# A change to a kernel

A Trainium2 kernel in raw Bass. Each change is traced through the code before it is run; then its result is given, and at the end why.

## The inputs

From the reference program:

~~~python
kernel_name = 'mk_perceiver_d2_seqx_r4_f7acd6'
~~~

The reference program's inputs, by name, type and shape:

~~~text
x: float32 [2, 256, 256]
ctx_1024: float32 [2, 4096, 256]
L0_xattn_Wq: float32 [256, 256]
L0_xattn_bq: float32 [256]
L0_xattn_Wk: float32 [256, 256]
L0_xattn_bk: float32 [256]
L0_attn_Wq: float32 [256, 256]
L0_attn_bq: float32 [256]
L0_attn_Wk: float32 [256, 256]
L0_attn_bk: float32 [256]
L0_attn_Wv: float32 [256, 256]
L0_attn_bv: float32 [256]
L0_attn_Wo: float32 [256, 256]
L0_attn_bo: float32 [256]
L0_attn_beta: float32 [1]
L0_ffn_cn_w1: float32 [256, 256]
L0_ffn_cn_b1: float32 [256]
L0_ffn_cn_w2: float32 [256, 128]
L0_ffn_cn_b2: float32 [128]
L0_ffn_cn_w3: float32 [128, 64]
L0_ffn_cn_b3: float32 [64]
L0_ffn_cn_w4: float32 [64, 1]
L0_ffn_cn_b4: float32 [1]
L0_ffn_gc_w1: float32 [256, 128]
L0_ffn_gc_b1: float32 [128]
L0_ffn_gc_w2: float32 [128, 64]
L0_ffn_gc_b2: float32 [64]
L0_ffn_gc_w3: float32 [64, 1]
L0_ffn_gc_b3: float32 [1]
L0_ffn_adaptive_range: float32 [1]
L1_xattn_Wq: float32 [256, 256]
L1_xattn_bq: float32 [256]
L1_xattn_Wk: float32 [256, 256]
L1_xattn_bk: float32 [256]
L1_xattn_Wv: float32 [256, 256]
L1_xattn_bv: float32 [256]
L1_attn_Q: float32 [16, 64, 256]
L1_attn_K: float32 [16, 64, 256]
L1_attn_VO: float32 [16, 256, 256]
L1_ffn_in_proj_w: float32 [768, 256]
L1_ffn_in_proj_b: float32 [768]
L1_ffn_out_proj_w: float32 [256, 256]
L1_ffn_out_proj_b: float32 [256]
L1_ffn_ln1_g: float32 [256]
L1_ffn_ln1_b: float32 [256]
L1_ffn_ln2_g: float32 [256]
L1_ffn_ln2_b: float32 [256]
L1_ffn_wg: float32 [256, 8]
L1_ffn_w1: float32 [8, 256, 1024]
L1_ffn_b1: float32 [8, 1024]
L1_ffn_w2: float32 [8, 1024, 256]
L1_ffn_b2: float32 [8, 256]
~~~

## The kernel

This version passes the check below. Parts that the changes do not touch are left out, as marked.

~~~python
from contextlib import ExitStack
from itertools import chain
import math
import numpy as np
import concourse.bass as bass
from concourse import mybir
ALU = mybir.AluOpType
ACT = mybir.ActivationFunctionType
AX = mybir.AxisListType
F32 = mybir.dt.float32
F16 = mybir.dt.float16
U32 = mybir.dt.uint32
P = 128
B, SEQ, D = 2, 256, 256
N = B * SEQ
NT = N // P
DC = D // P
KV = 4096
CH = 512
NCH = KV // CH
KT = CH // P
NG = B * NCH
NU = NT
NJ = NU * NCH
SRING = 12
AHEAD = 3
EPS = 1e-5
SHIFT = 10 * math.log(2.0)
SCALES = (1.0 / 32, 1.0 / 16)
H2, D2 = 64, 4
H5, R5 = 16, 64
H6, HD6 = 4, 64
E6, FF, CAP = 8, 1024, 64
FC = FF // P
CYCLES = 3
COLS = ["x_bq0", "x_bq1", "x_bk0", "x_bk1", "y_bq0", "y_bq1", "y_bk0", "y_bk1", "cn_b1_0", "cn_b1_1", "cn_b2",
        "cn_b3", "cn_b4", "gc_b1", "gc_b2", "gc_b3", "beta", "ar", "sgn0", "sgn1", "neghalf"]
COL = {n: i for i, n in enumerate(COLS)}
NORMS = [("x", 0), ("x", 1), ("a", 0), ("f", 0), ("y", 0), ("a", 1), ("f", 1), ("y", 1), ("l", 0), ("l", 1), ("m", 0),
         ("m", 1)]
LA_WAIT = 4
NORM = {n: i for i, n in enumerate(NORMS)}
def steps_of(order):
    return [(kind, u, c) for kind, u, c0, c1 in order for c in range(c0, c1)]
ORDER = steps_of([step for u in range(0, NU, 2) for step in (
    ("S", u, 0, 8), ("S", u + 1, 0, 4), ("A", u, 0, 4), ("S", u + 1, 4, 8), ("A", u, 4, 8), ("A", u + 1, 0, 8))])
PREP_AT = [g - 1 if g < NCH else NCH + 3 * (g - NCH) for g in range(1, NG)]
SIDE_AT = ([4, 5, 6, 8, 9] + [31 + i for i in range(16)] + [47 + (5 * i) // 6 for i in range(22)], [i * 32 // 38 for i in range(38)])
def side_banks(what):
    return (4, 5, 7) if what == "x" else (2, 3, 7)
def ahead(order, i, n):
    j = i + n
    return order[j][1:] if 0 <= j < len(order) and order[j][0] == "A" else None
def finishes(order, i, n):
    j = i - n
    return order[j][1] if 0 <= j < len(order) and order[j][0] == "A" and order[j][2] == NCH - 1 else None
def build(nc, x, ctx, consts, cols, w_x, w_a, w_ao, b_a, w_f1, w_f2, w_f3, w_f4, w_g1, w_g2, w_g3, w_y, w_yv, b_yv,
          w_l, w_vo, w_in, w_out, rows6, w_gate, w_e1, b_e1, w_e2, b_e2, consts6, out):
    with ExitStack() as stack:
        def sb(name, shape, dt=F32):
            return stack.enter_context(nc.sbuf_tensor(name, shape, dt))
        sems = {}
        def s(name):
            if name not in sems:
                sems[name] = stack.enter_context(nc.semaphore(name))
            return sems[name]
        ps = stack.enter_context(nc.psum_tensor("ps", [P, 8, 512], F32))
        def bank(i, **dims):
            return ps[:, i, :] if not dims else ps[:, i, :].rearrange("p (a b) -> p a b", **dims)
        ctx_nat = sb("ctx_nat", [P, B * KV // P * D])
        ctx_tr = sb("ctx_tr", [P, DC * B * KV])
        arena = sb("arena", [P, 8192])
        work = sb("work", [P, 4096])
        wts = sb("wts", [P, 4224])
        X = sb("X", [P, NT, D])
        pth = sb("pth", [P, 2, CH], F16)
        ptl = sb("ptl", [P, 2, CH], F16)
        qtl = sb("qtl", [P, 2, DC, N], F16)
        const = sb("const", [P, 3, P])
        ident, tri, tris = const[:, 0, :], const[:, 1, :], const[:, 2, :]
        ones = sb("ones", [P, P])
        col = sb("col", [P, len(COLS)])
        w41 = sb("w41", [64, 2])
        bst = sb("bst", [P, 2, 6])
        mv = sb("mv", [P, 2, 2])
        rstd = sb("rstd", [P, 2])
        mx = sb("mx", [P, NU, NCH])
        ls = sb("ls", [P, NU, NCH])
        small = sb("small", [P, 64])
        rq, rqs, mrow, negb, ebias, lsum, rl = (small[:, 4 * i:4 * i + 4] for i in range(7))
        tg, cA, cB, cA7, g1s, g2s, becol, b4h, b3h = (small[:, 28 + i:29 + i] for i in range(9))
        gsum = small[:, 37:39]
        CN = ctx_nat[:, :].bitcast(F16).rearrange("p (t h d) -> p t h d", h=2, d=D)
        CT = ctx_tr[:, :].bitcast(F16).rearrange("p (c h k) -> p c h k", c=DC, h=2)
        S = arena[:, 0:SRING * CH].rearrange("p (n k) -> p n k", n=SRING)
        stage = work[:, 0:2048].rearrange("p (r t d) -> p r t d", r=2, d=D)
        xn = work[:, 2048:2560].rearrange("p (t d) -> p t d", d=D)
        xnT = work[:, 2560:3072].rearrange("p (c n) -> p c n", c=DC)
        qT = work[:, 3072:3584].rearrange("p (c n) -> p c n", c=DC)
        ident16 = work[:, 3584:3648].bitcast(F16)
        on = work[:, 3584:3840]
        onT = work[:, 3840:4096].rearrange("p (c n) -> p c n", c=DC)
        wa = arena[:, 6144:7680].rearrange("p (c n) -> p c n", c=DC)
        wao = arena[:, 7680:8192].rearrange("p (c n) -> p c n", c=DC)
        F2 = work[:, 0:2048].rearrange("p (t f) -> p t f", t=2)
        qk2 = [work[:, 3072:3584], work[:, 2048:2560]]
        v2 = work[:, 3584:4096].rearrange("p (t d) -> p t d", t=2)
        t2 = work[:, 2560:3072]
        s2 = sb("s2", [P, P])
        h1, h2, h3 = work[:, 0:512].rearrange("p (c n) -> p c n", c=2), work[:, 512:768], work[0:64, 768:1024]
        th, cpl, tw = work[:, 1024:1280], work[:, 1280:1536], work[:, 1536:2048].rearrange("p (c n) -> p c n", c=2)
        def cut(a, shape, **dims):
            n = int(np.prod(shape))
            ap = wts[0:P, a:a + n]
            return ap if len(shape) == 1 else ap.rearrange("p (c n) -> p c n", c=shape[0])
        wx = wts[:, 0:1024].rearrange("p (w c n) -> p w c n", w=2, c=DC)
        ba = wts[:, 1024:2048]
        wyv = cut(2048, (DC, D))
        byv = wts[:, 2560:2816]
        wf1 = cut(2816, (DC, D))
        wf2 = cut(3328, (DC, P))
        wf3 = wts[:, 3584:3648]
        wf4 = wts[0:64, 3648:3776]
        wg1 = cut(3776, (DC, P))
        wg2 = wts[:, 4032:4096]
        wg3 = wts[0:64, 4096:4224]
        wl = ctx_nat[:, 0:4096].rearrange("p (j c n) -> p j c n", j=H5 // 2, c=DC)
        QL5 = ctx_tr[:, 0:4096].bitcast(F16).rearrange("p (h j n) -> p h j n", h=2, j=H5 // 2)
        KL5 = ctx_tr[:, 4096:12288].bitcast(F16).rearrange("p (h j e n) -> p h j e n", h=2, j=H5 // 2, e=2)
        xl5 = ctx_tr[:, 12288:13312].bitcast(F16).rearrange("p (h t d) -> p h t d", h=2, t=NT)
        xT5 = ctx_tr[:, 13312:14336].rearrange("p (c n) -> p c n", c=DC)
        P5 = ctx_tr[:, 14336:15360].rearrange("p (r t u) -> p r t u", r=2, t=2)
        oT5 = ctx_tr[:, 15360:16384].rearrange("p (r c n) -> p r c n", r=2, c=DC)
        vo = arena[:, :].rearrange("p (h c n) -> p h c n", h=H5, c=DC)
        nb5, l5 = small[:, 40:44].rearrange("p (r t) -> p r t", r=2), small[:, 44:48].rearrange("p (r t) -> p r t", r=2)
        tail, rest = ctx_tr[:, 12288:16384], arena[:, 4096:8192]
        w1 = ctx_nat[:, :].rearrange("p (e c f) -> p e c f", e=E6, c=DC)
        w2 = [ctx_tr[:, 2048 * e:2048 * e + 2048] if e < 6 else arena[:, 2048 * (e - 6):2048 * (e - 5)] for e in range(E6)]
        w2 = [w.rearrange("p (f n) -> p f n", f=FC) for w in w2]
        w6i = work[:, 0:1536].rearrange("p (c n) -> p c n", c=DC)
# ... lines 141 to 154 left out
        ST = rest[:, 2048:4096].rearrange("p (g n) -> p g n", g=E6 // 2)
# ... lines 156 to 170 left out
        NLN = len(NORMS)
        block = stack.enter_context(nc.Block())
        @block.sync
        def _(sp):
            sp.dma_start(X[:, :, :], x_tiles).then_inc(s("x_in"), 16)
            sp.dma_start(const[:, :, :], consts).then_inc(s("const_in"), 16)
            sp.dma_start(col[:, :], cols).then_inc(s("const_in"), 16)
            sp.dma_start(wx, w_x).then_inc(s("wx_in"), 16)
            for g in range(NG):
                if g >= 2:
                    sp.wait_ge(s("ctx_hi"), g - 1)
                    sp.wait_ge(s("ctx_lo"), g - 1)
                sp.dma_start(stage[:, g % 2], ctx_tiles[g]).then_inc(s("ctx_in%d" % (g % 2)), 16)
                if g == 3:
                    sp.dma_start(wa, w_a).then_inc(s("wa_in"), 16)
                    sp.dma_start(wao, w_ao).then_inc(s("wa_in"), 16)
                    sp.dma_start(ba, b_a.partition_broadcast(P)).then_inc(s("wa_in"), 16)
                if g == 6:
                    for dst, src in ((wf1, w_f1), (wf2, w_f2), (wf3, w_f3), (wg1, w_g1),
                                     (wg2, w_g2), (w41[:, 0:1], w_f4), (w41[:, 1:2], w_g3)):
                        sp.dma_start(dst, src).then_inc(s("wf_in"), 16)
            sp.wait_ge(s("px_qt"), 2)
            sp.dma_start(wx, w_y).then_inc(s("wx_in"), 16)
            sp.dma_start(wyv, w_yv).then_inc(s("wyv_in"), 16)
            sp.dma_start(byv, b_yv.partition_broadcast(P)).then_inc(s("wyv_in"), 16)
            sp.wait_ge(s("av"), NJ + 2 * NCH)
            for j in range(4):
                sp.dma_start(wl[:, 2 * j:2 * j + 2], w_l[:, 2 * j:2 * j + 2]).then_inc(s("wl_in%d" % j), 16)
            load_w1 = lambda e: sp.dma_start(w1[:, e], w_e1[e].rearrange("(c p) f -> p c f", p=P)).then_inc(s("w1_in%d" % e), 16)
            load_w2 = lambda e: sp.dma_start(w2[e], w_e2[e].rearrange("(f p) d -> p f d", p=P)).then_inc(s("w2_in%d" % e), 16)
            load_w1(2)
            load_w1(3)
            sp.wait_ge(s("pt"), 2 * NJ)
            for q in range(4):
                hs = slice(4 * q, 4 * q + 4)
                sp.dma_start(vo[:, hs], w_vo[hs].rearrange("h (c p) n -> p h c n", p=P)).then_inc(s("vo_in%d" % q), 16)
            sp.wait_ge(s("av"), 2 * NJ)
            for e in range(4, E6):
                load_w1(e)
            for dst, src in ((w6i, w_in), (w6o, w_out), (wgt, w_gate), (b1c, b_e1), (r6, rows6.partition_broadcast(P))):
                sp.dma_start(dst, src).then_inc(s("w6_in"), 16)
            for e in range(E6):
                sp.dma_start(b2r[64 * (e % 2):64 * (e % 2) + 64, e // 2, :], b_e2[e].partition_broadcast(64)).then_inc(s("w6_in"), 16)
            sp.wait_ge(s("l_proj"), H5 // 2)
            sp.dma_start(work[:, 3072:3600], consts6).then_inc(s("w6_in"), 16)
            load_w1(0)
            load_w1(1)
            sp.wait_ge(s("l_vo"), H5)
            load_w2(6)
            load_w2(7)
            sp.wait_ge(s("l_pv"), 2 * H5)
            for e in range(6):
                load_w2(e)
            sp.wait_ge(s("x_final"), 1)
            sp.dma_start(out_tiles, X[:, :, :]).then_inc(s("stored"), 16)
            sp.wait_ge(s("stored"), 16)
        @block.tensor
        def _(pe):
            def turn_norm(what, b):
                k = NORM[what, b]
                pe.wait_ge(s("xn"), k + 1)
                if k == 0:
                    pe.wait_ge(s("const_in"), 32)
                for c in range(DC):
                    for t in range(2):
                        mm = pe.transpose(ps[:, side_banks(what)[0], (c * 2 + t) * P:(c * 2 + t + 1) * P],
                                          xn[:, t, c * P:(c + 1) * P], ident)
                mm.then_inc(s("xn_turned"), 1)
# ... lines 239 to 265 left out
            def linear_attention(b):
# ... lines 267 to 271 left out
                pe.wait_ge(s("wa_in"), 48)
                lhs = lambda t, c: xnT[:, c, t * P:(t + 1) * P]
                for t in range(2):
                    for c in range(DC):
# ... lines 276 to 284 left out
                for t in range(2):
                    pe.wait_ge(s("a_F"), 2 * b + t + 1)
                    if t:
                        pe.wait_ge(s("a_o"), 2 * b + 1)
                    for i, (o, f) in enumerate(((ps[:, 2, :], lambda r: F2[:, r, 0:512]), (ps[:, 3, :], lambda r: F2[:, r, 512:1024]),
                                                (ps[:, 7, 0:D], lambda r: qk2[r][:, D:2 * D]))):
                        if t:
                            pe.matmul(o, ones[:, :], f(0), start=True, stop=False)
# ... lines 293 to 358 left out
            def side(b):
                yield from linear_attention(b)
                yield from feed_forward(b)
                yield from project("y", b)
            def prep(g):
                pe.wait_ge(s("ctx_hi"), g + 1)
                pe.wait_ge(s("ctx_lo"), g + 1)
                if g >= 1:
                    pe.wait_ge(s("ctT_hi"), g)
                    pe.wait_ge(s("ctT_lo"), g)
                for h in range(2):
                    to = ps[:, 2 + h, :].bitcast(F16).rearrange("p (c k) -> p c k", c=DC)
                    for t in range(KT):
                        for c in range(DC):
                            mm = pe.transpose(to[:, c, t * P:(t + 1) * P], CN[:, g * KT + t, h, c * P:(c + 1) * P],
                                              ident16[:, :])
                mm.then_inc(s("ctT_ps"), 1)
            def scores(L, u, c):
# ... lines 377 to 381 left out
                    pe.wait_ge(s("ctT_hi"), b * NCH + c + 1)
                    pe.wait_ge(s("ctT_lo"), b * NCH + c + 1)
                if n >= 2:
                    pe.wait_ge(s("score_copied"), n - 1)
                k0 = b * KV + c * CH
                for i, (qh, kh) in enumerate(((0, 0), (0, 1), (1, 0))):
                    for d in range(DC):
                        mm = pe.matmul(ps[:, n % 2, :], qtl[:, qh, d, u * P:(u + 1) * P], CT[:, d, kh, k0:k0 + CH],
                                       start=(i == 0 and d == 0), stop=(i == 2 and d == DC - 1))
                mm.then_inc(s("score"), 1)
            def turn(L, u, c):
                j = L * NJ + u * NCH + c
                pe.wait_ge(s("exp"), j + 1)
                if j >= 2:
                    pe.wait_ge(s("pt_hi"), j - 1)
                    pe.wait_ge(s("pt_lo"), j - 1)
                else:
                    pe.wait_ge(s("qt_lo"), B)
                for i in range(KT):
                    mm = pe.transpose(ps[:, 4 + j % 2, i * P:(i + 1) * P], S[:, (j) % SRING, i * P:(i + 1) * P], ident)
                mm.then_inc(s("pt"), 1)
            def values(L, u, c):
                j = L * NJ + u * NCH + c
                pe.wait_ge(s("pt_lo"), j + 1)
                if c == 0 and L * NU + u >= 1:
                    pe.wait_ge(s("acc_free"), L * NU + u)
                for i in range(KT):
                    t = (u // 2) * (KV // P) + c * KT + i
                    pe.matmul(ps[:, 6, :], pth[:, j % 2, i * P:(i + 1) * P], CN[:, t].rearrange("p h d -> p (h d)"),
                              start=(c == 0 and i == 0), stop=False, skip_group_check=True)
                    mm = pe.matmul(ps[:, 6, 0:D], ptl[:, j % 2, i * P:(i + 1) * P], CN[:, t, 0, :],
                                   start=False, stop=(c == NCH - 1 and i == KT - 1), skip_group_check=True)
                mm.then_inc(s("av"), 1)
            def finish_turn(u):
                pe.wait_ge(s("y_on"), u + 1)
                for c in range(DC):
                    mm = pe.transpose(ps[:, 6, c * P:(c + 1) * P], on[:, c * P:(c + 1) * P], ident)
                mm.then_inc(s("y_onT_ps"), 1)
            def finish_v(u):
                pe.wait_ge(s("y_onT"), u + 1)
                pe.wait_ge(s("wyv_in"), 32)
                for c in range(DC):
                    mm = pe.matmul(ps[:, 6, D:2 * D], onT[:, c, :], wyv[:, c, :], start=(c == 0), stop=(c == DC - 1))
                mm.then_inc(s("y_v"), 1)
            def attend(L, side_of):
                order = ORDER
                if L == 0:
                    prep(0)
                for i, (kind, u, c) in enumerate(order):
                    if L == 0 and i in PREP_AT:
                        prep(PREP_AT.index(i) + 1)
                    if ahead(order, i, 1):
                        turn(L, *ahead(order, i, 1))
                    if L == 1 and finishes(order, i, 1) is not None and kind == "S":
                        finish_turn(finishes(order, i, 1))
                    if L == 1 and finishes(order, i, 2) is not None and order[i - 1][0] == "S":
                        finish_v(finishes(order, i, 2))
                    if kind == "S":
                        scores(L, u, c)
                    else:
                        values(L, u, c)
                    if L == 1 and finishes(order, i, 0) is not None and (i + 1 == len(order) or order[i + 1][0] == "A"):
                        finish_turn(u)
                        finish_v(u)
                    for _ in range(SIDE_AT[L].count(i)):
                        next(side_of, None)
                for _ in side_of:
                    pass
            def low_rank_attention():
                for b in range(B):
                    turn_norm("l", b)
                pe.wait_ge(s("xnT"), NORM["l", 1] + 1)
                for j in range(H5 // 2):
                    pe.wait_ge(s("wl_in%d" % (j // 2)), 16)
                    if j >= 2:
                        pe.wait_ge(s("l_lo"), j - 1)
                    for i in range(2):
                        for c in range(DC):
                            mm = pe.matmul(ps[:, 2 * (j % 2) + i, :], wl[:, j, c, i * P:(i + 1) * P], xT5[:, c, :],
                                           start=(c == 0), stop=(c == DC - 1))
                    mm.then_inc(s("l_proj"), 1)
                def scores5(i):
                    h, b = i // 2, i % 2
                    if i >= 2:
                        pe.wait_ge(s("l_exp"), 2 * (i - 1))
                    for t in range(2):
                        for n, (qh, kh) in enumerate(((0, 0), (0, 1), (1, 0))):
                            mm = pe.matmul(ps[:, i % 2, t * SEQ:(t + 1) * SEQ],
                                           QL5[:, qh, h // 2, b * SEQ + t * P:b * SEQ + (t + 1) * P],
                                           KL5[:, kh, h // 2, h % 2, b * SEQ:(b + 1) * SEQ], start=(n == 0), stop=(n == 2))
                    mm.then_inc(s("l_score"), 1)
                def turn5(i):
                    pe.wait_ge(s("l_norm"), i + 1)
                    if i >= 2:
                        pe.wait_ge(s("l_pt_lo"), i - 1)
                    for u in range(2):
                        for t in range(2):
                            mm = pe.transpose(ps[:, 2 + i % 2, (2 * u + t) * P:(2 * u + t + 1) * P],
                                              P5[:, i % 2, t, u * P:(u + 1) * P], ident)
                    mm.then_inc(s("l_pt"), 1)
                def mix5(i):
# ... lines 483 to 486 left out
                    for d in range(DC):
                        n = 0
                        for u in range(2):
                            pu = slice(u * SEQ, (u + 1) * SEQ)
                            for xh, pt in ((0, pth), (1, pth), (0, ptl)):
                                mm = pe.matmul(ps[:, 4 + i % 2, d * SEQ:(d + 1) * SEQ], xl5[:, xh, 2 * b + u, d * P:(d + 1) * P],
                                               pt[:, i % 2, pu], start=(n == 0), stop=(n == 5))
                                n += 1
                    mm.then_inc(s("l_pv"), 1)
                def out5(i):
                    h, b = i // 2, i % 2
                    pe.wait_ge(s("l_ot"), i + 1)
                    pe.wait_ge(s("vo_in%d" % (h // 4)), 16)
                    for t in range(2):
                        for c in range(DC):
                            mm = pe.matmul(ps[:, 6 + b, t * D:(t + 1) * D], oT5[:, i % 2, c, t * P:(t + 1) * P], vo[:, h, c, :],
                                           start=(h == 0 and t == 0 and c == 0), stop=(h == H5 - 1 and c == DC - 1),
                                           skip_group_check=True)
                    mm.then_inc(s("l_vo"), 1)
# ... lines 506 to 517 left out
            def turn_tiles(src, n0, name):
                for b in range(B):
                    for c in range(DC):
                        for t in range(2):
                            mm = pe.transpose(ps[:, n0 + b, (c * 2 + t) * P:(c * 2 + t + 1) * P],
                                              src[:, 2 * b + t, c * P:(c + 1) * P], ident)
                    mm.then_inc(s(name), 1)
# ... lines 525 to 553 left out
            def experts():
# ... lines 555 to 590 left out
                def turn_hidden(g):
                    pe.wait_ge(s("m_h"), 2 * g + 2)
                    if g == 0:
                        pe.wait_ge(s("m_ST"), 4)
                    else:
                        pe.wait_ge(s("m_hT"), 2 * g)
                    for f in range(FC):
                        mm = pe.transpose(ps[:, 2 + f // 4, (f % 4) * P:(f % 4 + 1) * P], hh[g % 2][:, f * P:(f + 1) * P], ident)
                    mm.then_inc(s("m_hT_ps"), 1)
                def down(g):
                    pe.wait_ge(s("m_hT"), 2 * g + 2)
                    if g:
                        pe.wait_ge(s("m_y"), g)
                    for e in (2 * g, 2 * g + 1):
                        pe.wait_ge(s("w2_in%d" % e), 16)
                        o = 64 * (e % 2)
                        for f in range(FC):
                            mm = pe.matmul(ps[o:o + 64, 4, 0:D], hT[g % 2][:, f, o:o + 64], w2[e][:, f, :],
                                           start=(f == 0), stop=(f == FC - 1))
                    mm.then_inc(s("m_y_ps"), 1)
                def combine(g):
                    pe.wait_ge(s("m_y"), g + 1)
                    for t in range(NT):
                        mm = pe.matmul(ps[:, 6 + t // 2, (t % 2) * D:(t % 2 + 1) * D], ST[:, g, t * P:(t + 1) * P], yy[:, g, :],
                                       start=(g == 0 and t % 2 == 0), stop=(g == E6 // 2 - 1), skip_group_check=True)
                    mm.then_inc(s("m_comb"), 1)
                G = E6 // 2
# ... lines 618 to 634 left out
        def _(act):
            def project(what, b):
                k = (what == "y") * B + b
                yield
                yield
                yield
                yield
                act.wait_ge(s("px_qt"), k + 1)
                if k >= 2:
                    act.wait_ge(s("score"), (b + 1) * 2 * NCH)
                act.activation(qtl[:, 0, :, b * SEQ:(b + 1) * SEQ], bank(7, a=DC), ACT.Copy).then_inc(s("qt_hi"), 1)
                yield
            def linear_attention(b):
# ... lines 648 to 660 left out
                act.wait_ge(s("a_oT_ps"), b + 1)
                act.activation(t2, ps[:, 2, :], ACT.Copy).then_inc(s("a_oT"), 1)
                yield
                yield
# ... lines 665 to 695 left out
                    yield
                    act.wait_ge(s("f_4"), n + 1)
                    if n >= 1:
                        act.wait_ge(s("f_x"), n)
                    act.activation(th, ps[:, 7, SEQ:2 * SEQ], ACT.Tanh, bias=b4h, scale=0.5).then_inc(s("f_th"), 1)
                    yield
                yield
            def side(b):
                yield from linear_attention(b)
                yield from feed_forward(b)
                yield from project("y", b)
            def cut_hi(g):
                act.wait_ge(s("ctx_in%d" % (g % 2)), 16 * (g // 2 + 1))
                act.activation(CN[:, g * KT:(g + 1) * KT, 0, :], stage[:, g % 2], ACT.Copy).then_inc(s("ctx_hi"), 1)
            def prep_out(g):
                act.wait_ge(s("ctT_ps"), g + 1)
                act.activation(CT[:, :, 0, g * CH:(g + 1) * CH],
                               ps[:, 2, :].bitcast(F16).rearrange("p (c k) -> p c k", c=DC), ACT.Copy).then_inc(s("ctT_hi"), 1)
            def exp(L, u, c):
                j = L * NJ + u * NCH + c
                if c == 0:
                    act.wait_ge(s("ebias"), L * NU + u + 1)
                    act.wait_ge(s("score_copied"), L * NJ + (u + 1) * NCH)
                act.activation(S[:, j % SRING, :], S[:, j % SRING, :], ACT.Exp, bias=ebias[:, u:u + 1],
                               scale=SCALES[L], accum_out=ls[:, u, c:c + 1]).then_inc(s("exp"), 1)
            def pt_hi(L, u, c):
                j = L * NJ + u * NCH + c
                act.wait_ge(s("pt"), j + 1)
                if j >= 2:
                    act.wait_ge(s("av"), j - 1)
                act.activation(pth[:, j % 2, :], ps[:, 4 + j % 2, :], ACT.Copy).then_inc(s("pt_hi"), 1)
            def score_copy(L, u, c):
                n = L * NJ + u * NCH + c
                act.wait_ge(s("score"), n + 1)
                if n >= SRING:
                    act.wait_ge(s("pt"), n - SRING + 1)
                act.activation(S[:, n % SRING, :], ps[:, n % 2, :], ACT.Copy).then_inc(s("score_copied"), 1)
            def attend(L, side_of):
                order = ORDER
                if L == 0:
                    cut_hi(0)
                    cut_hi(1)
                    prep_out(0)
                for i, (kind, u, c) in enumerate(order):
                    if ahead(order, i, AHEAD):
                        exp(L, *ahead(order, i, AHEAD))
                    if L == 0 and i in PREP_AT:
                        g = PREP_AT.index(i) + 1
                        if g + 1 < NG:
                            cut_hi(g + 1)
                        prep_out(g)
                    if ahead(order, i, 1):
                        pt_hi(L, *ahead(order, i, 1))
                    if kind == "S":
                        score_copy(L, u, c)
                    for _ in range(SIDE_AT[L].count(i)):
                        next(side_of, None)
                for _ in side_of:
                    pass
            def low_rank_attention():
                act.wait_ge(s("score"), 2 * NJ)
                for b in range(B):
                    act.wait_ge(s("xn"), NORM["l", b] + 1)
                    act.activation(xl5[:, 0, 2 * b:2 * b + 2, :], xn, ACT.Copy).then_inc(s("l_x_hi"), 1)
                for j in range(H5 // 2):
                    act.wait_ge(s("l_proj"), j + 1)
                    act.activation(QL5[:, 0, j, :], ps[:, 2 * (j % 2), :], ACT.Copy)
                    for e in range(2):
                        r = slice(64 * e, 64 * e + 64)
                        o = act.activation(KL5[r, 0, j, e, :], ps[r, 2 * (j % 2) + 1, :], ACT.Copy)
                    o.then_inc(s("l_hi"), 1)
                def exp5(i):
                    act.wait_ge(s("l_max"), i + 1)
                    if i >= 2:
                        act.wait_ge(s("l_pt"), i - 1)
                    for t in range(2):
                        act.activation(P5[:, i % 2, t, :], ps[:, i % 2, t * SEQ:(t + 1) * SEQ], ACT.Exp, bias=nb5[:, i % 2, t:t + 1],
                                       scale=1.0 / 16, accum_out=l5[:, i % 2, t:t + 1]).then_inc(s("l_exp"), 1)
                def hi5(i):
                    act.wait_ge(s("l_pt"), i + 1)
                    if i >= 2:
                        act.wait_ge(s("l_pv"), i - 1)
                    act.activation(pth[:, i % 2, :], ps[:, 2 + i % 2, :], ACT.Copy).then_inc(s("l_pt_hi"), 1)
                def oT(i):
                    act.wait_ge(s("l_pv"), i + 1)
                    if i >= 2:
                        act.wait_ge(s("l_vo"), i - 1)
                    act.activation(oT5[:, i % 2], bank(4 + i % 2, a=DC), ACT.Copy).then_inc(s("l_ot"), 1)
                for i in range(2 * H5 + 3):
                    if i < 2 * H5:
# ... lines 786 to 790 left out
            def last_part():
                act.wait_ge(s("m_sub"), 1)
                act.activation(sc, sc, ACT.Exp, scale=HD6 ** -0.5).then_inc(s("m_exp"), 1)
                act.wait_ge(s("m_oT_ps"), 1)
                act.activation(oT6[:, :, 0:SEQ], bank(6, a=DC), ACT.Copy).then_inc(s("m_oT"), 1)
                act.wait_ge(s("m_yT_ps"), 1)
                act.activation(x0T[:, :, 0:SEQ], bank(4, a=DC), ACT.Copy).then_inc(s("m_yT"), 1)
                act.wait_ge(s("m_sub8"), 1)
                act.activation(e8, e8, ACT.Exp).then_inc(s("m_exp8"), 1)
                act.wait_ge(s("m_dis_ps"), 1)
                act.activation(disT[:, 0, :], ps[:, 0, :], ACT.Copy).then_inc(s("m_dis"), 1)
                for g in (0, 2):
                    act.wait_ge(s("m_ST_ps"), g + 1)
                    act.activation(ST[:, g, :], ps[:, 2 + g, :], ACT.Copy).then_inc(s("m_ST"), 1)
                for g in range(E6 // 2):
                    act.wait_ge(s("m_h_ps"), g + 1)
                    if g >= 2:
                        act.wait_ge(s("m_hT_ps"), g - 1)
                    act.activation(hh[g % 2][:, 0:512], ps[:, 0, :], ACT.Copy).then_inc(s("m_h"), 1)
            C = lambda name, n=P: col[0:n, COL[name]:COL[name] + 1]
            act.wait_ge(s("const_in"), 32)
# ... lines 812 to 821 left out
        def _(pool):
            def layernorm(what, b):
                pool.wait_ge(s("var"), NORM[what, b] + 1)
                nh = col[:, COL["neghalf"]:COL["neghalf"] + 1].broadcast_to([P, 2])
                pool.tensor_tensor(rstd[:, :], mv[:, :, 1], nh, ALU.pow).then_inc(s("rstd"), 1)
            def linear_attention(b):
                layernorm("a", b)
                for t in range(2):
                    n = 2 * b + t
                    pool.wait_ge(s("a_soft"), n + 1)
                    f4 = F2[:, t, :].rearrange("p (h a d) -> p h a d", a=D2, d=D2)
                    k4 = qk2[t][:, D:2 * D].rearrange("p (h a) -> p h a", a=D2).unsqueeze(3).broadcast_to([P, H2, D2, D2])
                    v4 = v2[:, t, :].rearrange("p (h d) -> p h d", d=D2).unsqueeze(2).broadcast_to([P, H2, D2, D2])
                    pool.tensor_tensor(f4, k4, v4, ALU.mult).then_inc(s("a_F"), 1)
# ... lines 836 to 843 left out
            for h in range(2):
                for e in range(2):
                    r = slice(64 * e, 64 * e + 64)
                    pool.memset(KL5[r, h, :, 1 - e, :].bitcast(U32), 0).then_inc(s("l_zero"), 1)
                    pool.wait_ge(s("l_zero"), 2 * h + e + 1)
# ... lines 849 to 856 left out
        def _(dve):
            steps = [0]
            def link(ins):
                steps[0] += 1
                ins.then_inc(s("dve_chain"), 1)
                dve.wait_ge(s("dve_chain"), steps[0])
            told = {}
            def publish(ins, name):
                told[name] = told.get(name, 0) + 1
                ins.then_inc(s(name), 1)
                dve.wait_ge(s(name), told[name])
            C = lambda name, n=P: col[0:n, COL[name]:COL[name] + 1]
            def layernorm(what, b, to=None):
# ... lines 870 to 882 left out
                for t in range(2):
                    last = dve.tensor_scalar(to[:, t, :], X[:, 2 * b + t, :], mv[:, t, 0:1], rstd[:, t:t + 1],
                                             ALU.subtract, ALU.mult)
                last.then_inc(s("xn"), 1)
            def turned(what, b):
                k = NORM[what, b]
                dve.wait_ge(s("xn_turned"), k + 1)
                dve.tensor_copy(xnT, bank(side_banks(what)[0], a=DC)).then_inc(s("xnT"), 1)
            def project(what, b):
# ... lines 892 to 904 left out
                dve.wait_ge(s("px_qt"), k + 1)
                r = slice(2 * b, 2 * b + 2)
                if k >= 2:
                    dve.wait_ge(s("exp"), (b + 1) * 2 * NCH)
# ... lines 909 to 911 left out
                dve.tensor_tensor(qtl[:, 1, :, b * SEQ:(b + 1) * SEQ], bank(b2, a=DC), qtl[:, 0, :, b * SEQ:(b + 1) * SEQ],
                                  ALU.subtract).then_inc(s("qt_lo"), 1)
                yield
            def linear_attention(b):
# ... lines 916 to 919 left out
                yield
                heads4 = lambda t: qk2[t].rearrange("p (g d) -> p g d", d=D2)
                for t in range(2):
                    n = 2 * b + t
# ... lines 924 to 929 left out
                    link(dve.tensor_reduce(s2[:, :], heads4(t), AX.X, ALU.max))
                    publish(dve.tensor_tensor(heads4(t), heads4(t), s2[:, :].unsqueeze(2).broadcast_to([P, P, D2]), ALU.subtract), "a_sub")
                for t in range(2):
                    dve.wait_ge(s("a_exp"), 2 * b + t + 1)
# ... lines 934 to 939 left out
                for t in range(2):
# ... lines 941 to 944 left out
                    for half in range(2):
                        hs = slice(half * 32, half * 32 + 32)
                        cum = ps[:, 2 + half, :].rearrange("p (h a d) -> p h a d", a=D2, d=D2)
                        link(dve.tensor_tensor(t4, cum, q4[:, hs, :].unsqueeze(3).broadcast_to([P, 32, D2, D2]), ALU.mult))
                        link(dve.tensor_reduce(v2[:, t, half * P:(half + 1) * P].rearrange("p (h d) -> p h d", d=D2),
                                               t2.rearrange("p (h a d) -> p h d a", a=D2, d=D2), AX.X, ALU.add))
# ... lines 951 to 994 left out
            def side(b):
                yield from linear_attention(b)
                yield from feed_forward(b)
                yield from project("y", b)
            def cut_lo(g):
                dve.wait_ge(s("ctx_in%d" % (g % 2)), 16 * (g // 2 + 1))
                dve.wait_ge(s("ctx_hi"), g + 1)
                dve.tensor_tensor(CN[:, g * KT:(g + 1) * KT, 1, :], stage[:, g % 2], CN[:, g * KT:(g + 1) * KT, 0, :],
                                  ALU.subtract).then_inc(s("ctx_lo"), 1)
            def prep_out(g):
                dve.wait_ge(s("ctT_ps"), g + 1)
                dve.tensor_copy(CT[:, :, 1, g * CH:(g + 1) * CH].bitcast(U32),
                                ps[:, 3, :].bitcast(U32).rearrange("p (c k) -> p c k", c=DC)).then_inc(s("ctT_lo"), 1)
            def score_max(L, u, c):
                n = L * NJ + u * NCH + c
                dve.wait_ge(s("score_copied"), n + 1)
                dve.tensor_reduce(mx[:, u, c:c + 1], S[:, n % SRING, :], AX.X, ALU.max).then_inc(s("score_max"), 1)
                if c < NCH - 1:
                    return
                dve.wait_ge(s("score_max"), n + 1)
                link(dve.tensor_reduce(mrow[:, u:u + 1], mx[:, u, :], AX.X, ALU.max))
                link(dve.tensor_scalar(negb[:, u:u + 1], mrow[:, u:u + 1], rq[:, u:u + 1], -SCALES[L], ALU.add, ALU.mult))
                if L:
                    dve.wait_ge(s("exp"), (u + 1) * NCH)
                dve.tensor_tensor(ebias[:, u:u + 1], negb[:, u:u + 1], rqs[:, u:u + 1], ALU.add).then_inc(s("ebias"), 1)
            def pt_lo(L, u, c):
                j = L * NJ + u * NCH + c
                dve.wait_ge(s("pt_hi"), j + 1)
                dve.tensor_tensor(ptl[:, j % 2, :], ps[:, 4 + j % 2, :], pth[:, j % 2, :], ALU.subtract).then_inc(s("pt_lo"), 1)
            def finish(L, u):
                dve.wait_ge(s("exp"), L * NJ + (u + 1) * NCH)
                link(dve.tensor_reduce(lsum[:, u:u + 1], ls[:, u, :], AX.X, ALU.add))
                link(dve.reciprocal(rl[:, u:u + 1], lsum[:, u:u + 1]))
                dve.wait_ge(s("av"), L * NJ + (u + 1) * NCH)
                if L == 0:
                    xs = X[:, u, :]
                    link(dve.scalar_tensor_tensor(xs, ps[:, 6, 0:D], rl[:, u:u + 1], xs, ALU.mult, ALU.add))
                    publish(dve.scalar_tensor_tensor(xs, ps[:, 6, D:2 * D], rl[:, u:u + 1], xs, ALU.mult, ALU.add), "acc_free")
                else:
                    if u:
                        dve.wait_ge(s("y_onT_ps"), u)
                    link(dve.tensor_scalar(on, ps[:, 6, 0:D], rl[:, u:u + 1], None, ALU.mult))
                    dve.scalar_tensor_tensor(on, ps[:, 6, D:2 * D], rl[:, u:u + 1], on, ALU.mult, ALU.add).then_inc(s("y_on"), 1)
            def finish_turn(u):
                dve.wait_ge(s("y_onT_ps"), u + 1)
                dve.tensor_copy(onT, ps[:, 6, 0:D].rearrange("p (c n) -> p c n", c=DC)).then_inc(s("y_onT"), 1)
            def finish_v(u):
                dve.wait_ge(s("y_v"), u + 1)
                dve.wait_ge(s("wyv_in"), 32)
                xs = X[:, u, :]
                link(dve.tensor_tensor(xs, xs, ps[:, 6, D:2 * D], ALU.add))
                publish(dve.tensor_tensor(xs, xs, byv, ALU.add), "acc_free")
            def attend(L, side_of):
                order = ORDER
                if L == 0:
                    cut_lo(0)
                    cut_lo(1)
                    prep_out(0)
                for i, (kind, u, c) in enumerate(order):
                    if L == 0 and i in PREP_AT:
                        g = PREP_AT.index(i) + 1
                        if g + 1 < NG:
                            cut_lo(g + 1)
                        prep_out(g)
                    if ahead(order, i, 1):
                        pt_lo(L, *ahead(order, i, 1))
                    if L == 1 and finishes(order, i, 1) is not None and kind == "S":
                        finish_turn(finishes(order, i, 1))
                    if L == 1 and finishes(order, i, 2) is not None and order[i - 1][0] == "S":
                        finish_v(finishes(order, i, 2))
                    if kind == "S":
                        score_max(L, u, c)
                    elif c == NCH - 1:
                        finish(L, u)
                        if L == 1 and (i + 1 == len(order) or order[i + 1][0] == "A"):
                            finish_turn(u)
                            finish_v(u)
                    for _ in range(SIDE_AT[L].count(i)):
                        next(side_of, None)
                for _ in side_of:
                    pass
            def low_rank_attention():
                for b in range(B):
                    for _ in layernorm("l", b):
                        pass
                    dve.wait_ge(s("l_x_hi"), b + 1)
                    dve.tensor_tensor(xl5[:, 1, 2 * b:2 * b + 2, :], xn, xl5[:, 0, 2 * b:2 * b + 2, :], ALU.subtract)\
                        .then_inc(s("l_x_lo"), 1)
                    dve.wait_ge(s("xn_turned"), NORM["l", b] + 1)
                    dve.tensor_copy(xT5[:, :, b * SEQ:(b + 1) * SEQ], bank(2, a=DC)).then_inc(s("xnT"), 1)
                    dve.wait_ge(s("l_x_lo"), b + 1)
                for j in range(H5 // 2):
                    dve.wait_ge(s("l_hi"), j + 1)
                    dve.tensor_tensor(QL5[:, 1, j, :], ps[:, 2 * (j % 2), :], QL5[:, 0, j, :], ALU.subtract)
                    for e in range(2):
                        r = slice(64 * e, 64 * e + 64)
                        o = dve.tensor_tensor(KL5[r, 1, j, e, :], ps[r, 2 * (j % 2) + 1, :], KL5[r, 0, j, e, :], ALU.subtract)
                    o.then_inc(s("l_lo"), 1)
                def max5(i):
                    dve.wait_ge(s("l_score"), i + 1)
                    link(dve.tensor_reduce(nb5[:, i % 2, :], bank(i % 2, a=2), AX.X, ALU.max))
                    dve.tensor_scalar(nb5[:, i % 2, :], nb5[:, i % 2, :], -1.0 / 16, None, ALU.mult).then_inc(s("l_max"), 1)
                def lo5(i):
                    dve.wait_ge(s("l_pt_hi"), i + 1)
                    dve.tensor_tensor(ptl[:, i % 2, :], ps[:, 2 + i % 2, :], pth[:, i % 2, :], ALU.subtract)\
                        .then_inc(s("l_pt_lo"), 1)
                def norm5(i):
                    dve.wait_ge(s("l_exp"), 2 * i + 2)
                    link(dve.reciprocal(l5[:, i % 2, :], l5[:, i % 2, :]))
                    for t in range(2):
                        o = dve.tensor_scalar(P5[:, i % 2, t, :], P5[:, i % 2, t, :], l5[:, i % 2, t:t + 1], 1024.0, ALU.mult, ALU.mult)
                    o.then_inc(s("l_norm"), 1)
# ... lines 1107 to 1118 left out
            def norm_tiles(a, k, g, beta):
# ... lines 1120 to 1127 left out
                for t in range(NT):
                    o = dve.tensor_scalar(a[:, t, :], a[:, t, :], mv4[:, t, 0:1], rstd4[:, t:t + 1], ALU.subtract, ALU.mult)
                link(o)
                link(dve.tensor_tensor(a, a, g.unsqueeze(1).broadcast_to([P, NT, D]), ALU.mult))
                return dve.tensor_tensor(a, a, beta.unsqueeze(1).broadcast_to([P, NT, D]), ALU.add)
            def last_attention():
# ... lines 1134 to 1146 left out
                for j in range(2):
# ... lines 1148 to 1150 left out
                    link(dve.tensor_reduce(sc[:, j].rearrange("p l m h -> p (l m h)"), prod.rearrange("p (g d) -> p g d", d=HD6),
                                           AX.X, ALU.add))
                lmh = lambda a: a.rearrange("p j l m h -> p (j l) m h")
                jl = lambda a: a.rearrange("p j l h -> p (j l) h")
                link(dve.tensor_tensor(jl(smx), lmh(sc)[:, :, 0, :], lmh(sc)[:, :, 1, :], ALU.max))
                publish(dve.tensor_tensor(lmh(sc), lmh(sc), jl(smx).unsqueeze(2).broadcast_to([P, 4, 2, H6]), ALU.subtract), "m_sub")
                dve.wait_ge(s("m_exp"), 1)
                link(dve.tensor_tensor(jl(smx), lmh(sc)[:, :, 0, :], lmh(sc)[:, :, 1, :], ALU.add))
# ... lines 1159 to 1177 left out
            def experts():
# ... lines 1179 to 1181 left out
                dve.wait_ge(s("m_logit"), 1)
                by_e = lambda a: a.unsqueeze(2).broadcast_to([P, NT, E6])
                by_t = lambda a: a.unsqueeze(1).broadcast_to([P, NT, E6])
                link(dve.tensor_copy(lg, ps[:, 6, 0:NT * E6].rearrange("p (t e) -> p t e", t=NT)))
                link(dve.tensor_reduce(m8, lg, AX.X, ALU.max))
                dve.tensor_tensor(e8, lg, by_e(m8), ALU.subtract).then_inc(s("m_sub8"), 1)
                link(dve.tensor_tensor(oh, lg, by_e(m8), ALU.is_equal))
                link(dve.tensor_tensor(oh, oh, by_t(rev), ALU.mult))
# ... lines 1190 to 1211 left out
                G = E6 // 2
                def h_out(g):
                    dve.wait_ge(s("m_h_ps"), g + 1)
                    dve.wait_ge(s("m_h"), 2 * g + 1)
                    if g >= 2:
                        dve.wait_ge(s("m_hT_ps"), g - 1)
                    dve.tensor_copy(hh[g % 2][:, 512:1024], ps[:, 1, :]).then_inc(s("m_h"), 1)
                def hT_out(g):
                    dve.wait_ge(s("m_hT_ps"), g + 1)
                    for f in range(2):
                        bias = b1c[:, 2 * g:2 * g + 2, 4 * f:4 * f + 4].rearrange("p e f -> p f e").unsqueeze(3)\
                            .broadcast_to([P, 4, 2, 64])
                        dve.tensor_tensor(hT[g % 2][:, 4 * f:4 * f + 4, :].rearrange("p f (e n) -> p f e n", e=2),
                                          ps[:, 2 + f, :].rearrange("p (f e n) -> p f e n", f=4, e=2), bias, ALU.add)\
                            .then_inc(s("m_hT"), 1)
                def y_out(g):
                    dve.wait_ge(s("m_y_ps"), g + 1)
                    dve.tensor_tensor(yy[:, g, :], ps[:, 4, 0:D], b2r[:, g, :], ALU.add).then_inc(s("m_y"), 1)
# ... lines 1230 to 1257 left out
def chunked(w):
    return w.reshape(-1, P, w.shape[-1]).transpose(1, 0, 2)
def lay_out(x, ctx_1024, **w):
# ... lines 1261 to 1265 left out
    a["consts"] = np.stack([k[:, None] == k, k[:, None] <= k, k[:, None] < k], 1).astype(np.float32)
    rep = lambda v: np.broadcast_to(v, (P,))
    pad = lambda v: np.concatenate([v, np.zeros(P - len(v), v.dtype)])
    sgn = np.where(k < P // 2, 1, -1).astype(np.float32)
    a["cols"] = np.stack([
# ... lines 1271 to 1283 left out
    a["w_l"] = qk.transpose(4, 1, 3, 0, 2).reshape(P, H5 // 2, DC, 2 * P)
    a["w_vo"] = w["L1_attn_VO"]
    a["w_in"], a["w_out"] = chunked(w["L1_ffn_in_proj_w"].T), chunked(w["L1_ffn_out_proj_w"].T)
    a["rows6"] = cat([w["L1_ffn_in_proj_b"], w["L1_ffn_out_proj_b"], w["L1_ffn_ln1_g"], w["L1_ffn_ln1_b"], w["L1_ffn_ln2_g"],
# ... lines 1288 to 1295 left out
def kernel(**inputs):
    import concourse.bacc as bacc
    from concourse.bass_utils import run_bass_kernel_spmd as run
    arrays = lay_out(**{k: np.asarray(v) for k, v in inputs.items()})
    nc = bacc.Bacc("TRN2", target_bir_lowering=False, num_devices=1)
    args = {n: nc.dram_tensor("in_" + n, a.shape, mybir.dt.from_np(a.dtype), kind="ExternalInput").ap() for n, a in arrays.items()}
    out = nc.dram_tensor("out", (N, D), F32, kind="ExternalOutput").ap()
    build(nc, out=out, **args)
    r = run(nc, [{"in_" + n: a for n, a in arrays.items()}], core_ids=[0])
    return r.results[0]["out"].reshape(B, SEQ, D)
~~~

## The check

Each version is built for the chip and then run in the instruction-level simulator with its race detector on. The run must end, and the outputs must be finite and agree with the reference within bounds. A version can fail by a data race, a semaphore race, a deadlock, NaN or inf, wrong values, a read of memory that it has not written, or a refusal by the build. The simulator fills memory that was never written with NaN and refuses most reads of bytes that still belong to an earlier tile.

## Change 1, to the kernel above

~~~diff
--- before.py
+++ after.py
@@ -22,8 +22,10 @@
 NG = B * NCH
 NU = NT
 NJ = NU * NCH
-SRING = 12
+SRING = 11
 AHEAD = 3
+TURN = 2
+PRING = 3
 EPS = 1e-5
 SHIFT = 10 * math.log(2.0)
 SCALES = (1.0 / 32, 1.0 / 16)
@@ -43,9 +45,9 @@
 def steps_of(order):
     return [(kind, u, c) for kind, u, c0, c1 in order for c in range(c0, c1)]
 ORDER = steps_of([step for u in range(0, NU, 2) for step in (
-    ("S", u, 0, 8), ("S", u + 1, 0, 4), ("A", u, 0, 4), ("S", u + 1, 4, 8), ("A", u, 4, 8), ("A", u + 1, 0, 8))])
+    ("S", u, 0, 8), ("S", u + 1, 0, 3), ("A", u, 0, 4), ("S", u + 1, 3, 8), ("A", u, 4, 8), ("A", u + 1, 0, 8))])
 PREP_AT = [g - 1 if g < NCH else NCH + 3 * (g - NCH) for g in range(1, NG)]
-SIDE_AT = ([4, 5, 6, 8, 9] + [31 + i for i in range(16)] + [47 + (5 * i) // 6 for i in range(22)], [i * 32 // 38 for i in range(38)])
+SIDE_AT = ([3, 5, 6, 7, 8] + [31 + i for i in range(16)] + [47 + (5 * i) // 6 for i in range(22)], [i * 32 // 38 for i in range(38)])
 def side_banks(what):
     return (4, 5, 7) if what == "x" else (2, 3, 7)
 def ahead(order, i, n):
@@ -93,6 +95,8 @@
         CN = ctx_nat[:, :].bitcast(F16).rearrange("p (t h d) -> p t h d", h=2, d=D)
         CT = ctx_tr[:, :].bitcast(F16).rearrange("p (c h k) -> p c h k", c=DC, h=2)
         S = arena[:, 0:SRING * CH].rearrange("p (n k) -> p n k", n=SRING)
+        pt3 = arena[:, SRING * CH:(SRING + 1) * CH].bitcast(F16).rearrange("p (h k) -> p h k", h=2)
+        PH, PL = [pth[:, 0], pth[:, 1], pt3[:, 0]], [ptl[:, 0], ptl[:, 1], pt3[:, 1]]
         stage = work[:, 0:2048].rearrange("p (r t d) -> p r t d", r=2, d=D)
         xn = work[:, 2048:2560].rearrange("p (t d) -> p t d", d=D)
         xnT = work[:, 2560:3072].rearrange("p (c n) -> p c n", c=DC)
@@ -200,11 +204,14 @@
             load_w2 = lambda e: sp.dma_start(w2[e], w_e2[e].rearrange("(f p) d -> p f d", p=P)).then_inc(s("w2_in%d" % e), 16)
             load_w1(2)
             load_w1(3)
+            load_vo = lambda q: sp.dma_start(vo[:, 4 * q:4 * q + 4], w_vo[4 * q:4 * q + 4].rearrange("h (c p) n -> p h c n", p=P))\
+                .then_inc(s("vo_in%d" % q), 16)
             sp.wait_ge(s("pt"), 2 * NJ)
-            for q in range(4):
-                hs = slice(4 * q, 4 * q + 4)
-                sp.dma_start(vo[:, hs], w_vo[hs].rearrange("h (c p) n -> p h c n", p=P)).then_inc(s("vo_in%d" % q), 16)
+            load_vo(0)
+            load_vo(1)
             sp.wait_ge(s("av"), 2 * NJ)
+            load_vo(2)
+            load_vo(3)
             for e in range(4, E6):
                 load_w1(e)
             for dst, src in ((w6i, w_in), (w6o, w_out), (wgt, w_gate), (b1c, b_e1), (r6, rows6.partition_broadcast(P))):
@@ -407,9 +414,9 @@
                     pe.wait_ge(s("acc_free"), L * NU + u)
                 for i in range(KT):
                     t = (u // 2) * (KV // P) + c * KT + i
-                    pe.matmul(ps[:, 6, :], pth[:, j % 2, i * P:(i + 1) * P], CN[:, t].rearrange("p h d -> p (h d)"),
+                    pe.matmul(ps[:, 6, :], PH[j % PRING][:, i * P:(i + 1) * P], CN[:, t].rearrange("p h d -> p (h d)"),
                               start=(c == 0 and i == 0), stop=False, skip_group_check=True)
-                    mm = pe.matmul(ps[:, 6, 0:D], ptl[:, j % 2, i * P:(i + 1) * P], CN[:, t, 0, :],
+                    mm = pe.matmul(ps[:, 6, 0:D], PL[j % PRING][:, i * P:(i + 1) * P], CN[:, t, 0, :],
                                    start=False, stop=(c == NCH - 1 and i == KT - 1), skip_group_check=True)
                 mm.then_inc(s("av"), 1)
             def finish_turn(u):
@@ -430,8 +437,8 @@
                 for i, (kind, u, c) in enumerate(order):
                     if L == 0 and i in PREP_AT:
                         prep(PREP_AT.index(i) + 1)
-                    if ahead(order, i, 1):
-                        turn(L, *ahead(order, i, 1))
+                    if ahead(order, i, TURN):
+                        turn(L, *ahead(order, i, TURN))
                     if L == 1 and finishes(order, i, 1) is not None and kind == "S":
                         finish_turn(finishes(order, i, 1))
                     if L == 1 and finishes(order, i, 2) is not None and order[i - 1][0] == "S":
@@ -721,9 +728,9 @@
             def pt_hi(L, u, c):
                 j = L * NJ + u * NCH + c
                 act.wait_ge(s("pt"), j + 1)
-                if j >= 2:
-                    act.wait_ge(s("av"), j - 1)
-                act.activation(pth[:, j % 2, :], ps[:, 4 + j % 2, :], ACT.Copy).then_inc(s("pt_hi"), 1)
+                if j >= PRING:
+                    act.wait_ge(s("av"), j - PRING + 1)
+                act.activation(PH[j % PRING], ps[:, 4 + j % 2, :], ACT.Copy).then_inc(s("pt_hi"), 1)
             def score_copy(L, u, c):
                 n = L * NJ + u * NCH + c
                 act.wait_ge(s("score"), n + 1)
@@ -744,8 +751,8 @@
                         if g + 1 < NG:
                             cut_hi(g + 1)
                         prep_out(g)
-                    if ahead(order, i, 1):
-                        pt_hi(L, *ahead(order, i, 1))
+                    if ahead(order, i, TURN):
+                        pt_hi(L, *ahead(order, i, TURN))
                     if kind == "S":
                         score_copy(L, u, c)
                     for _ in range(SIDE_AT[L].count(i)):
@@ -1020,7 +1027,7 @@
             def pt_lo(L, u, c):
                 j = L * NJ + u * NCH + c
                 dve.wait_ge(s("pt_hi"), j + 1)
-                dve.tensor_tensor(ptl[:, j % 2, :], ps[:, 4 + j % 2, :], pth[:, j % 2, :], ALU.subtract).then_inc(s("pt_lo"), 1)
+                dve.tensor_tensor(PL[j % PRING], ps[:, 4 + j % 2, :], PH[j % PRING], ALU.subtract).then_inc(s("pt_lo"), 1)
             def finish(L, u):
                 dve.wait_ge(s("exp"), L * NJ + (u + 1) * NCH)
                 link(dve.tensor_reduce(lsum[:, u:u + 1], ls[:, u, :], AX.X, ALU.add))
@@ -1056,8 +1063,8 @@
                         if g + 1 < NG:
                             cut_lo(g + 1)
                         prep_out(g)
-                    if ahead(order, i, 1):
-                        pt_lo(L, *ahead(order, i, 1))
+                    if ahead(order, i, TURN):
+                        pt_lo(L, *ahead(order, i, TURN))
                     if L == 1 and finishes(order, i, 1) is not None and kind == "S":
                         finish_turn(finishes(order, i, 1))
                     if L == 1 and finishes(order, i, 2) is not None and order[i - 1][0] == "S":
~~~

### Trace

1. Diff, hunk by hunk.
 - Constants: `SRING` 12→11, new `TURN = 2` and `PRING = 3`.
 - `ORDER`: the split of `("S", u + 1, ...)` moves from 4 to 3. `SIDE_AT[0]` begins `[3, 5, 6, 7, 8]`.
 - New view `pt3` over `arena` columns 5632 to 6143, and lists `PH`, `PL` whose third entries are its halves.
 - sync: `vo` chunks 0 and 1 stay behind `pt`; chunks 2 and 3 move behind `av`.
 - PE: `values` reads `PH`/`PL[j % PRING]`, and `turn` runs two steps ahead.
 - ACT: `pt_hi` waits on `av` at `j - PRING + 1`, writes `PH`, and runs two steps ahead.
 - DVE: `pt_lo` uses `PL`/`PH`, two steps ahead.

2. Layout. S takes 11·512 = 5632 columns. `pt3` takes 5632:6144, and `wa` starts at 6144. The 512 fp32 columns become 1024 fp16, viewed as h=2 by k=512, so `pt3[:, 0]` and `pt3[:, 1]` are each [128, 512], the same shape as `pth[:, 0]`. No new allocation is made. The new operands are fp16 SBUF slices with element-aligned starts, feeding a matmul, an activation output and one SBUF operand of a DVE subtract whose other input is PSUM. The Trainium skill's PSUM page allows VectorE one PSUM tensor input, and there is one here. These are legal.

3. Who writes `pt3` before its first read? j=2 is the first with j%3 = 2. `pt_hi` writes `PH[2]`, `pt_lo` writes `PL[2]` after `dve.wait_ge(s("pt_hi"), j + 1)`, and `values` waits `pt_lo >= j + 1`. Writers and readers all use `PH`/`PL[j % PRING]`, so one index runs through them.

4. Is a slot of the ring of three overwritten while PE still reads it? `pt_hi(j)` replaces the data of j-3. It needs `values(j-3)` complete, that is `av >= j-2`; the wait is `j - PRING + 1 = j-2`. For j=3 it is av≥1, for j=32 av≥30, for j=63 av≥61. `pt_lo` inherits this through `pt_hi`. The counter j runs over both layers, so the modulus carries across the boundary.

5. PSUM banks 4 and 5 still alternate by j%2. `turn(j)` waits `pt_hi >= j-1` and `pt_lo >= j-1`, so both readers of j-2 have finished. ACT and DVE reads of one bank are ordered by the `pt_hi` wait. The earlier issue does not weaken this, since the waits count j and not steps.

6. Step positions per pair: S u at 0–7, S u+1 c0–2 at 8–10, A u c0–3 at 11–14, S u+1 c3–7 at 15–19, A u c4–7 at 20–23, A u+1 at 24–31. The pair is still 32 steps long, so `PREP_AT`, the sides from 31 on, and the finishes at 23 and 31 keep their places. j and n each rise by one along the order.

7. S ring reuse. `score_copy` of n waits `pt >= n-10`.
 - n=10 at step 10 has no wait.
 - n=11 at step 15 needs pt≥1; `turn(0)` is at step 9.
 - n=15 at step 19 needs pt≥5; `turn(4)`, for the A at 20, is at step 18. `exp(4)` on ACT is at step 17. This is the tight point, and it is satisfied before ACT must stop at step 19.
 - Second pair: n=26 at step 42 needs pt≥16, and `turn(15)` was at step 29. n=31 at step 51 needs pt≥21, and `turn(20)` is at step 50.
 With a split at 3, eleven tiles are copied before the first A, exactly the ring. DVE's maximum reads come before `ebias`, which precedes `exp` and hence `pt`.

8. Can `exp` now run too early? `exp(0)` is at ACT step 8, before `score_copy(8)`. It needs `score_copied >= 8` (steps 0–7) and `ebias >= 1`, published by DVE at step 7. For u=1, `exp(8)` is at step 21, with the last copy and `ebias` at step 19. No later step is needed.

9. Cycles among the engines, in a run of A steps with values(j) at step i. PE first issues `turn(j+2)`, needing `pt_lo >= j+1`, so `pt_lo(j)`, done at DVE step i-2. It also needs `exp(j+2)`, at ACT step i-1. ACT `pt_hi(j+2)` needs av≥j, from `values(j-1)` at PE step i-1. DVE `pt_lo(j+2)` then follows, and `finish` comes later in the DVE step. At step 23 of layer 1, PE does `turn(9)`, `values(7)`, `finish_turn`, `finish_v`; DVE does `pt_lo(9)`, `finish`, then both tails. `pt_hi(9)` needs only av≥7, from step 22. `values(8)` at 24 waits `acc_free`, which DVE publishes at 23. Every wait points to an earlier place in step order.

10. Query projection. `turn(0)` now comes at step 9 and waits `qt_lo >= B`. The five side calls end at step 8, each at the end of its step, on PE, ACT and DVE alike. ACT's `project` shows four yields, then the `qt_hi` copy and a yield: five calls. PE's body and part of DVE's are left out. The old version also had only five calls before its `turn(0)`, so the same five must already deliver `qt_lo`. Could moving a call to step 3 or 7 close a loop? Sides sit last in the step on all three engines, so their relative order is kept. Banks 4, 5 and 7 belong to x here, while `prep` uses 2 and 3; `turn(0)` and `turn(1)` touch 4 and 5 only after the `qt_lo` wait.

11. `vo` loads. Each chunk is 4·2·256 = 2048 columns. Chunks 0 and 1 cover 0:4096, S slots 0–7, last read by transposes, so `pt >= 64` closes them. Chunk 2 covers 4096:6144, slots 8–10 and `pt3`; `av >= 64` means `values(62)`, its last reader, has completed, with both writers before it. Chunk 3 covers `wa`/`wao`, and its new wait comes later than the old one. No load removed its increment, and `out5` still finds four `vo_in` semaphores. Nothing before `av = 64` needs chunks 2 or 3.

12. Does low-rank attention overwrite `pth`/`ptl` too early? `hi5(0)` has no `av` wait, and slots 0 and 1 were last read at j=63 and j=61. It waits `l_pt`, raised by a PE transpose queued after all `values`. The Trainium skill's PSUM page says matmuls start and complete in program order, and its TensorE page treats a transpose as a matmul. `lo5` follows `l_pt_hi`. The partly unseen side code uses names the diff does not redefine.

13. Weighing. No fault follows from the printed lines. The riskiest new access is the DMA of `vo` chunk 2 over `pt3`, closed by `sp.wait_ge(s("av"), 2 * NJ)`; next is the ring reuse, closed by `act.wait_ge(s("av"), j - PRING + 1)`. The residual doubt is a deadlock through unseen side code. The forecast is that the version passes.

Verdict before the run: it passes the check (chance of passing: 92 in 100).

### Result

The version passed the check.

## Why change 1 passed

A near version deadlocked:

~~~text
DeadlockException: Deadlock detected!
simulate(): machine quiescent with 44 timeline(s) still parked — deadlock:
  core 0 I-3791: parked on SemWait { wait: SyncWait { sync_type: semaphore, id: 118, ant_name: Some("pt"), wait_mode: sem_ge_imm, wait_value: Some(1), wait_reg: None }, receive_overhead_ns: 8 }
  core 0 I-456: parked on SemWait { wait: SyncWait { sync_type: semaphore, id: 151, ant_name: Some("qt_lo"), wait_mode: sem_ge_imm, wait_value: Some(2), wait_reg: None }, receive_overhead_ns: 29 }
[cut]
~~~

From that version to this one:

~~~diff
--- before.py
+++ after.py
@@ -48,5 +48,5 @@
     ("S", u, 0, 8), ("S", u + 1, 0, 3), ("A", u, 0, 4), ("S", u + 1, 3, 8), ("A", u, 4, 8), ("A", u + 1, 0, 8))])
 PREP_AT = [g - 1 if g < NCH else NCH + 3 * (g - NCH) for g in range(1, NG)]
-SIDE_AT = ([4, 5, 6, 8, 9] + [31 + i for i in range(16)] + [47 + (5 * i) // 6 for i in range(22)], [i * 32 // 38 for i in range(38)])
+SIDE_AT = ([3, 5, 6, 7, 8] + [31 + i for i in range(16)] + [47 + (5 * i) // 6 for i in range(22)], [i * 32 // 38 for i in range(38)])
 def side_banks(what):
     return (4, 5, 7) if what == "x" else (2, 3, 7)
~~~

The place most easily broken is the start of layer 0. With `TURN = 2` and the split at 3, the first A step is 11, so `turn(0)` issues at step 9 and waits `pe.wait_ge(s("qt_lo"), B)`, which is 2. Inside a step, `turn` and `pt_hi` come before the `next(side_of, None)` loop. ACT's printed `project` yields four times before its `qt_hi` copy, so that copy runs on the fifth side call, provided the layer 0 side work begins with `project`; the lines that set this up are left out.

`SIDE_AT` starting `[3, 5, 6, 7, 8]` puts that call at the end of step 8. The near version's `[4, 5, 6, 8, 9]` puts it at the end of step 9. There PE waits for `qt_lo` 2 before its own fifth call, and ACT waits in `pt_hi(0)` for `pt` 1 before its `qt_hi` copy. The message shows both values; it does not name the engines, so likely these are I-456 and I-3791. `qt_lo` subtracts `qtl[:, 0, ...]`, which that copy writes, and DVE waits for `qt_hi` before it subtracts, so neither wait can end. The DVE and PE lines of that side work are partly left out.

The kernel before the change had the calls at 4 to 9 too, but `TURN` was effectively 1 and A began at step 12, so `turn(0)` came at step 11. The rule comes from the code: waits block an engine's later instructions in its program order.

On a chip. No chip run of this version is shown, and a pass in the simulator leaves that open.

The trace in hindsight. The forecast was right. Step 10 decided it: it places `turn(0)` at step 9, ends the five side calls at step 8, and counts ACT's `qt_hi` copy as the fifth call. It did not spell out that a fifth call at step 9 would deadlock, and it rests partly on left-out `project` lines. The pass settles its residual doubt about a deadlock there, in the simulator.

Step 9 has one false phrase: "`pt_hi(9)` needs only av≥7". `pt_hi` also waits `act.wait_ge(s("pt"), j + 1)`, so `pt` ≥ 10 in layer-local counts. That wait is met by `turn(9)`, issued in the same step, so the conclusion stands.

The ring counts in steps 4 and 7 and the `vo` ranges in step 11 recount correctly.

To carry over. When a change issues a consumer earlier in a step schedule, recount where every generator call that feeds its wait falls, including whether it sits before or after that wait within the same step on each engine.
